# A change to a kernel

A Trainium2 kernel in raw Bass. Each change is traced through the code before it is run; then its result is given, and at the end why.

## The inputs

From the reference program:

~~~python
kernel_name = 'mk_gnn_ffn_d1_gnn_r32_f92a8b'
_drawn_inputs = setup_inputs
def setup_inputs(seed: int=0):
    np.random.seed(seed)
    _w = jnp.asarray
    def _rec_inputs():
        import jax
        import jax.numpy as jnp
        _gk = jax.random.key(seed)
        x = -0.0003019 + 1 * jax.random.normal(jax.random.fold_in(_gk, 1), (10000, 1024), jnp.float32)
        src = jax.random.randint(jax.random.fold_in(_gk, 2), (5000,), 0, 10000, jnp.int32)
        dst = jnp.minimum((10000 * jax.random.uniform(jax.random.fold_in(_gk, 3), (5000,)) ** 2.0).astype(jnp.int32), 9999)
        _o = jnp.argsort(dst, stable=True)
        src = src[_o]
        dst = dst[_o]
        return (x, src, dst)
    x, src, dst = _rec_inputs()
    def _L0_gnn_setup():
        import jax, jax.numpy as jnp
        import numpy as np
        N = 625
        E = 10000
        D_IN = 1024
        D_OUT = 1024
        key = jax.random.key(seed)
        k1, k2, k3, k4 = jax.random.split(key, 4)
        x = jax.random.normal(k1, (N, D_IN), dtype=jnp.float32)
        edge_index = jax.random.randint(k2, (2, E), 0, N, dtype=jnp.int64)
        W = jax.random.normal(k3, (D_OUT, D_IN), dtype=jnp.float32) * (1.0 / np.sqrt(D_IN))
        b = jax.random.normal(k4, (D_OUT,), dtype=jnp.float32) * 0.01
        return {'x': x, 'edge_index': edge_index, 'W': W, 'b': b}
    _L0_gnn_all = _L0_gnn_setup()
    _L0_gnn_in = {k: v for k, v in _L0_gnn_all.items() if k in ('W', 'b')}
    del _L0_gnn_all
    def _L0_ffn_setup():
        import jax, jax.numpy as jnp
        import numpy as np
        B, S, D = (8, 128, 1024)
        E, R, K = (6, 16, 2)
        key = jax.random.key(seed)
        ks = jax.random.split(key, 9)
        sc = 0.02
        return {'x': jax.random.normal(ks[0], (B, S, D), jnp.float32), 'base_W': jax.random.normal(ks[1], (D, D), jnp.float32) * sc, 'base_b': jax.random.normal(ks[2], (D,), jnp.float32) * sc, 'shared_A': jax.random.normal(ks[3], (R, D), jnp.float32) * sc, 'shared_B': jax.random.normal(ks[4], (D, R), jnp.float32) * sc, 'routed_A': jax.random.normal(ks[5], (E, R, D), jnp.float32) * sc, 'routed_B': jax.random.normal(ks[6], (E, D, R), jnp.float32) * sc, 'router_W': jax.random.normal(ks[7], (E, D), jnp.float32) * sc, 'router_b': jax.random.normal(ks[8], (E,), jnp.float32) * sc}
    _L0_ffn_all = _L0_ffn_setup()
    _L0_ffn_in = {k: v for k, v in _L0_ffn_all.items() if k in ('base_W', 'base_b', 'shared_A', 'shared_B', 'routed_A', 'routed_B', 'router_W', 'router_b')}
    del _L0_ffn_all
    return {'x': x, 'src': src, 'dst': dst, 'L0_gnn_W': _L0_gnn_in['W'], 'L0_gnn_b': _L0_gnn_in['b'], 'L0_ffn_base_W': _L0_ffn_in['base_W'], 'L0_ffn_base_b': _L0_ffn_in['base_b'], 'L0_ffn_shared_A': _L0_ffn_in['shared_A'], 'L0_ffn_shared_B': _L0_ffn_in['shared_B'], 'L0_ffn_routed_A': _L0_ffn_in['routed_A'], 'L0_ffn_routed_B': _L0_ffn_in['routed_B'], 'L0_ffn_router_W': _L0_ffn_in['router_W'], 'L0_ffn_router_b': _L0_ffn_in['router_b']}
def setup_inputs(seed=0):
    import zlib
    import numpy as np
    out = dict(_drawn_inputs(seed))
    spreads = {}
    factors = {'L0_gnn_b': 7.577,
     'L0_ffn_base_b': 4.218,
     'L0_ffn_router_W': 7.87,
     'L0_ffn_router_b': 200.0}
    for name, (base, spread) in spreads.items():
        noise = np.random.default_rng([zlib.crc32(name.encode()), seed]).standard_normal(out[name].shape)
        drawn = base * np.exp(spread * noise) if base else spread * noise
        out[name] = jnp.asarray(drawn.astype(out[name].dtype))
    for name, factor in factors.items():
        out[name] = (out[name] * factor).astype(out[name].dtype)
    return out
~~~

## The kernel

This version passes the check below. Parts that the changes do not touch are left out, as marked.

~~~python
from contextlib import ExitStack
import concourse.bass as bass
from concourse import mybir
F32 = mybir.dt.float32
F32R = mybir.dt.float32r
BF16 = mybir.dt.bfloat16
I32 = mybir.dt.int32
U32 = mybir.dt.uint32
ALU = mybir.AluOpType
ACT = mybir.ActivationFunctionType
AX = mybir.AxisListType
P = 128
N = 10000
D = 1024
E = 5000
TILES = -(-N // P)
NPAD = TILES * P
CHUNKS = -(-E // P)
EPAD = CHUNKS * P
KB = D // P
HALF = 512
EXPERTS, RANK, TOPK = 6, 16, 2
ROUTED = RANK
LOGITS = RANK * (EXPERTS + 1)
HCOLS = LOGITS + EXPERTS
KLOW = LOGITS + 1
LN_EPS = 1e-5
GATE_EPS = 1e-6
GROUP = HALF // TILES
GROUPS = -(-CHUNKS // GROUP)
SPILLW = D + 1
FAR = 20000
class Chain:
    def __init__(self, sem, per):
        self.sem, self.per, self.tile, self.at = sem, per, 0, 0
    def start(self, tile):
        self.tile, self.at = tile, 0
    def link(self, eng, ins):
        self.at += 1
        ins.then_inc(self.sem, 1)
        eng.wait_ge(self.sem, self.tile * self.per + self.at)
    def end(self):
        assert self.at == self.per, (self.at, self.per)
class Step:
    def __init__(self, k, q):
        self.k, self.q, self.i = k, q, 2 * k + q
    def has(self, a):
        return not isinstance(self.i, int) or 0 <= self.i + a < TILES
    def tile(self, a):
        return self.i + a
    def par(self, a):
        return (self.q + a) % 2
    def half(self, a):
        return self.k + (self.q + a) // 2
def pipeline(eng, body, first, last):
    a, b = 2, TILES - 2
    b -= (b - a) % 2
    for i in range(first, a):
        body(Step(i // 2, i % 2))
    with eng.Fori(a // 2, b // 2) as k:
        body(Step(k, 0))
        body(Step(k, 1))
    for i in range(b, last + 1):
        body(Step(i // 2, i % 2))
def gnn_ffn(nc, x, src, dst, w_t, b, base_t, a_t, b_low, router_b, out, deg_dram, spill_dram):
    with ExitStack() as ctx:
        def sem(name):
            return ctx.enter_context(nc.semaphore(name))
        def bank(name):
            return ctx.enter_context(nc.psum_tensor(name, [P, HALF], F32))
# ... lines 71 to 73 left out
        def place(name, shape, dt, offset=None):
            n = size[dt]
            for s in shape[1:]:
                n *= s
            here = at[0] if offset is None else offset
            if offset is None:
                at[0] += -(-n // 32) * 32
            return nc.alloc_sbuf_tensor_at(name, shape, dt, offset=here), here
        def sb(name, shape, dt, offset=None):
            return place(name, shape, dt, offset)[0]
# ... lines 84 to 91 left out
        a_raw = sb("a_raw", [P, KB, HCOLS], F32, o)
        bl_hi = sb("bl_hi", [KLOW, D], F32R)
        bl_lo, o = place("bl_lo", [KLOW, D], F32R)
        bl_raw = sb("bl_raw", [KLOW, D], F32, o)
        shared_at = at[0]
        u_hi = sb("u_hi", [P, KB, P], F32R)
        u_lo = sb("u_lo", [P, KB, P], F32R)
        z_hi = sb("z_hi", [P, KB, P], F32R)
        z_lo = sb("z_lo", [P, KB, P], F32R)
        z = sb("z", [P, D], F32)
        y = [sb(f"y{q}", [P, D], F32) for q in range(2)]
        g_hi = sb("g_hi", [P, D], F32R)
        g_lo = sb("g_lo", [P, D], F32R)
        u = sb("u", [P, SPILLW], F32)
        xg = sb("xg", [P, D], F32)
        shared_end = at[0]
        xb = [sb(f"xb{q}", [P, D], F32) for q in range(2)]
        b_rows = sb("b_rows", [P, D], F32)
        ident = sb("ident", [P, P], F32)
        iota = sb("iota", [P, P], F32)
        sel = sb("sel", [P, P], F32R)
        rb_rows = sb("rb_rows", [P, EXPERTS], F32)
        before = sb("before", [P, EXPERTS, EXPERTS], F32)
        slot_row = sb("slot_row", [P, TILES], U32)
        slot_node = sb("slot_node", [P, TILES], F32)
        deg_col = sb("deg_col", [P, TILES], F32)
        tick = sb("tick", [P, 1], F32)
        tick_pool = sb("tick_pool", [P, 1], F32)
        row_now = sb("row_now", [P, 1], U32)
        neg_half = sb("neg_half", [P, 4], F32)
        pin = sb("pin", [P, 4], F32)
        pw = sb("pw", [P, 4], F32)
        st = sb("st", [P, 4, 6], F32)
        mv = sb("mv", [P, 2, 2], F32)
        scale = sb("scale", [P, 2], F32)
        shift = sb("shift", [P, 2], F32)
        dis = [sb(f"dis{q}", [P, 1], F32) for q in range(2)]
        ds = sb("ds", [P, 1], F32)
        sty = sb("sty", [P, 2, 6], F32)
        mvy = sb("mvy", [P, 2], F32)
        piny = sb("piny", [P, 1], F32)
        rstdy = sb("rstdy", [P, 1], F32)
        lg = sb("lg", [P, EXPERTS], F32)
        lg_max = sb("lg_max", [P, 1], F32)
        ex = sb("ex", [P, EXPERTS], F32)
        ex_sum = sb("ex_sum", [P, 1], F32)
        gate = sb("gate", [P, EXPERTS], F32)
        above = sb("above", [P, EXPERTS, EXPERTS], F32)
        tied = sb("tied", [P, EXPERTS, EXPERTS], F32)
        place_of = sb("place_of", [P, EXPERTS], F32)
        wt = sb("wt", [P, EXPERTS], F32)
        wt_sum = sb("wt_sum", [P, 1], F32)
        hs = sb("hs", [P, KLOW], F32)
        hs_hi = sb("hs_hi", [KLOW, P], F32R)
        hs_lo = sb("hs_lo", [KLOW, P], F32R)
# ... lines 147 to 181 left out
        ctx.enter_context(nc.sbuf_tensor("slab", [P, slab // 4 + 16], F32))
# ... lines 183 to 201 left out
        edge_chain = sem("edge_chain")
        row_copied, stats_ok, rstd_ok, scales_ok = (sem("row_copied"), sem("stats_ok"),
                                                    sem("rstd_ok"), sem("scales_ok"))
        g_ok, g_hi_ok, g_lo_ok, self_ok, self_full = (sem("g_ok"), sem("g_hi_ok"), sem("g_lo_ok"),
                                                      sem("self_ok"), sem("self_full"))
        sum_done, u_ok, ut_done, u_hi_ok, u_lo_ok = (sem("sum_done"), sem("u_ok"), sem("ut_done"),
                                                     sem("u_hi_ok"), sem("u_lo_ok"))
        prep_chain = sem("prep_chain")
# ... lines 210 to 227 left out
        spill_keys_done, spill_same_ok, spill_sum_done, spill_sum_ok = (
            sem("spill_keys_done"), sem("spill_same_ok"), sem("spill_sum_done"),
            sem("spill_sum_ok"))
        spill_added, spill_chain, spill_back, spill_pick = (
            sem("spill_added"), sem("spill_chain"), sem("spill_back"), sem("spill_pick"))
        def rows(t):
            return bass.ds(t * P, P)
        block = ctx.enter_context(nc.Block())
        @block.sync
        def _(sp):
            sp.dma_start(src_i[:], src.rearrange("(p c) -> p c", c=CHUNKS)).then_inc(edges_in, 16)
            sp.dma_start(dst_i[:], dst.rearrange("(p c) -> p c", c=CHUNKS)).then_inc(edges_in, 16)
            for k in range(KB):
                sp.dma_start(w_raw[:, k, :], w_t[k * P:(k + 1) * P, :]).then_inc(w_in[k], 16)
            for q in range(2):
                sp.dma_start(xb[q][:], x[q * P:(q + 1) * P, :]).then_inc(x_in[q], 16)
            sp.dma_start(b_rows[:], b.partition_broadcast(P)).then_inc(rows_in, 16)
            sp.dma_start(rb_rows[:], router_b.partition_broadcast(P)).then_inc(rows_in, 16)
            for k in range(KB):
                sp.dma_start(base_raw[:, k, :], base_t[k * P:(k + 1) * P, :]) \
                    .then_inc(base_in[k], 16)
            sp.dma_start(a_raw[:], a_t.rearrange("(k p) n -> p k n", p=P)).then_inc(a_in, 16)
            sp.dma_start(bl_raw[:], b_low).then_inc(bl_in, 16)
            sp.wait_ge(deg_ok, 1)
            sp.dma_start(deg_dram.rearrange("(t p) a -> t (p a)", p=P), deg_t[:]) \
                .then_inc(deg_stored, 16)
            def step(s):
                if s.has(-2):
                    sp.wait_ge(out_ok, 2 * (s.tile(-2) + 1))
                    sp.dma_start(out[rows(s.tile(-2)), :], y[s.par(-2)][:]).then_inc(out_stored, 16)
                if s.has(2):
                    sp.wait_ge(y_ok, 2 * (s.tile(0) + 1))
                    sp.dma_start(xb[s.par(2)][:], x[rows(s.tile(2)), :]) \
                        .then_inc(x_in[s.par(2)], 16)
            pipeline(sp, step, 0, TILES + 1)
            sp.wait_ge(deg_stored, 16)
            sp.wait_ge(out_stored, 16 * TILES)
        @block.gpsimd
        def _(pool):
            nc.gpsimd.memset(ident[:], 0.0).then_inc(zeroed, 1)
            nc.gpsimd.memset(low_b[:], 1.0).then_inc(zeroed, 1)
            nc.gpsimd.memset(before[:], 1.0).then_inc(zeroed, 1)
            nc.gpsimd.iota(iota_i[:], pattern=[[1, P]], base=0, channel_multiplier=0) \
                .then_inc(consts, 1)
            pool.wait_ge(zeroed, 3)
            nc.gpsimd.affine_select(out=ident[:], in_=ident[:], compare_op=ALU.not_equal, fill=1.0,
                                    base=0, pattern=[[-1, P]], channel_multiplier=1) \
                .then_inc(consts, 1)
            nc.gpsimd.affine_select(out=low_b[:], in_=low_b[:], compare_op=ALU.is_gt, fill=0.0,
                                    base=0, pattern=[[1, P]], channel_multiplier=-1) \
                .then_inc(consts, 1)
            nc.gpsimd.affine_select(out=before[:], in_=before[:], compare_op=ALU.is_gt, fill=0.0,
                                    base=0, pattern=[[1, EXPERTS], [-1, EXPERTS]],
                                    channel_multiplier=0).then_inc(consts, 1)
            nc.gpsimd.memset(ones_b[:], 1.0).then_inc(consts, 1)
            nc.gpsimd.memset(tick_pool[:], 1.0)
            nc.gpsimd.memset(ones[:], 1.0).then_inc(consts, 1)
            nc.gpsimd.memset(neg_half[:], -0.5).then_inc(consts, 1)
            nc.gpsimd.memset(pin[:], 1.0).then_inc(consts, 1)
            nc.gpsimd.memset(hs[:], 1.0).then_inc(consts, 1)
            for k in range(KB):
                pool.wait_ge(w_in[k], 16)
                pool.wait_ge(w_hi_ok, k + 1)
                nc.gpsimd.tensor_tensor(w_lo[:, k, :], w_raw[:, k, :], w_hi[:, k, :].bitcast(F32),
                                        ALU.subtract).then_inc(w_lo_ok, 1)
            for k in range(KB):
                pool.wait_ge(base_in[k], 16)
                pool.wait_ge(rest_hi_ok, k + 1)
                nc.gpsimd.tensor_tensor(base_lo[:, k, :], base_raw[:, k, :],
                                        base_hi[:, k, :].bitcast(F32), ALU.subtract) \
                    .then_inc(rest_lo_ok, 1)
            pool.wait_ge(a_in, 16)
            pool.wait_ge(bl_in, 16)
            pool.wait_ge(rest_hi_ok, KB + 2)
            nc.gpsimd.tensor_tensor(a_lo[:], a_raw[:], a_hi[:].bitcast(F32), ALU.subtract) \
                .then_inc(rest_lo_ok, 1)
            nc.gpsimd.tensor_tensor(bl_lo[:], bl_raw[:], bl_hi[:].bitcast(F32), ALU.subtract) \
                .then_inc(rest_lo_ok, 1)
            def gather(t):
                nc.gpsimd.tensor_copy(row_now[:], slot_row[:, bass.ds(t, 1)]).then_inc(row_copied, 1)
                nc.gpsimd.tensor_copy(pin[:, 2:3], deg_col[:, bass.ds(t, 1)]) \
                    .then_inc(row_copied, 1)
                pool.wait_ge(row_copied, 2 * (t + 1))
                nc.gpsimd.tensor_tensor(tick_pool[:], tick_pool[:], tick_pool[:], ALU.mult)
                nc.gpsimd.indirect_dma_start(
                    xg[:], None, x, bass.IndirectOffsetOnAxis(ap=row_now[:, 0:1], axis=0),
                    bounds_check=N - 1, oob_is_err=False).then_inc(rows_gathered, 16)
                nc.gpsimd.indirect_dma_start(
                    pin[:, 3:4], None, deg_dram,
                    bass.IndirectOffsetOnAxis(ap=row_now[:, 0:1], axis=0),
                    bounds_check=N - 1, oob_is_err=False).then_inc(degs_gathered, 16)
            pool.wait_ge(tables_ok, 1)
            pool.wait_ge(deg_stored, 16)
            spills = pool.value_load(spill_flag[0:1, 0:1], min_val=0, max_val=1)
            with pool.If(spills > 0):
                nc.gpsimd.iota(lane_i[:], pattern=[[0, 1]], base=0, channel_multiplier=1) \
                    .then_inc(spill_low_ok, 1)
                nc.gpsimd.memset(spill_low, 1.0).then_inc(spill_low_ok, 1)
                pool.wait_ge(spill_low_ok, 2)
                nc.gpsimd.affine_select(out=spill_low, in_=spill_low, compare_op=ALU.is_gt,
                                        fill=0.0, base=0, pattern=[[-1, P]],
                                        channel_multiplier=1).then_inc(spill_low_ok, 1)
                nc.gpsimd.memset(spill_ones, 1.0).then_inc(spill_low_ok, 1)
                pool.wait_ge(spill_keys_ok, 1)
                nc.gpsimd.memset(u[:], 0.0).then_inc(spill_zeroed, 1)
                nc.gpsimd.memset(xg[:], 0.0).then_inc(spill_zeroed, 1)
                pool.wait_ge(spill_zeroed, 2)
                with pool.Fori(0, TILES + 1) as t:
                    pool.dma_start(spill_dram[rows(t), :], u[:]).then_inc(spill_zero_ok, 16)
                pool.wait_ge(spill_zero_ok, 16 * (TILES + 1))
                pool.wait_ge(deg_stored, 16)
                with pool.Fori(0, CHUNKS) as c:
                    nc.gpsimd.tensor_copy(row_now[:], spill_row[:, bass.ds(c, 1)]) \
                        .then_inc(spill_copied, 1)
                    pool.wait_ge(spill_copied, c + 1)
                    nc.gpsimd.tensor_tensor(tick_pool[:], tick_pool[:], tick_pool[:], ALU.mult)
                    nc.gpsimd.indirect_dma_start(
                        xg[:], None, x, bass.IndirectOffsetOnAxis(ap=row_now[:, 0:1], axis=0),
                        bounds_check=N - 1, oob_is_err=False).then_inc(spill_in, 16)
                    nc.gpsimd.indirect_dma_start(
                        pin[:, 3:4], None, deg_dram,
                        bass.IndirectOffsetOnAxis(ap=row_now[:, 0:1], axis=0),
                        bounds_check=N - 1, oob_is_err=False).then_inc(spill_deg_in, 16)
                    pool.wait_ge(spill_deg_in, 16 * (c + 1))
                    pool.wait_ge(spill_var_ok, c + 1)
                    nc.gpsimd.tensor_tensor(pw[:], pin[:], neg_half[:], ALU.pow) \
                        .then_inc(spill_pow_ok, 1)
                    pool.wait_ge(spill_sum_ok, 2 * (c + 1))
                    nc.gpsimd.tensor_tensor(tick_pool[:], tick_pool[:], tick_pool[:], ALU.mult)
                    nc.gpsimd.indirect_dma_start(
                        spill_dram, bass.IndirectOffsetOnAxis(ap=target[:, 0:1], axis=0), u[:],
                        None, bounds_check=NPAD + P - 1, oob_is_err=True, compute_op=ALU.add) \
                        .then_inc(spill_added, 16)
                    pool.wait_ge(spill_added, 16 * (c + 1))
            nc.gpsimd.memset(xg[:], 0.0).then_inc(consts, 1)
            pool.wait_ge(consts, 10)
            gather(0)
            def step(s):
                if s.has(1):
                    n = s.tile(1)
                    pool.wait_ge(degs_gathered, 16 * (n + 1))
                    pool.wait_ge(stats_ok, n + 1)
                    if not (isinstance(n, int) and n == 0):
                        pool.wait_ge(scales_ok, n)
                        pool.wait_ge(sum_done, n)
                    nc.gpsimd.tensor_tensor(pw[:], pin[:], neg_half[:], ALU.pow) \
                        .then_inc(rstd_ok, 1)
                    pool.wait_ge(self_ok, 2 * (n + 1))
                    nc.gpsimd.tensor_tensor(tick_pool[:], tick_pool[:], tick_pool[:], ALU.mult)
                    with pool.If(spills > 0):
                        pool.dma_start(u[:], spill_dram[rows(n), :], accum_op=ALU.add) \
                            .then_inc(spill_back, 16)
                        pool.wait_ge(spill_back, 16 * (n + 1))
                    pool.sem_inc(self_full, 1)
                if s.has(2):
                    f = s.tile(2)
                    pool.wait_ge(g_hi_ok, f)
                    pool.wait_ge(g_lo_ok, 2 * f)
                    pool.wait_ge(rstd_ok, f)
                    gather(f)
                if s.has(0):
                    c = s.tile(0)
                    pool.wait_ge(ystats_ok, c + 1)
                    nc.gpsimd.tensor_tensor(rstdy[:], piny[:], neg_half[:, 0:1], ALU.pow) \
                        .then_inc(rstdy_ok, 1)
            pipeline(pool, step, -1, TILES - 1)
        @block.scalar
        def _(act):
            for k in range(KB):
                act.wait_ge(w_in[k], 16)
                nc.scalar.activation(w_hi[:, k, :], w_raw[:, k, :], ACT.Copy).then_inc(w_hi_ok, 1)
            for k in range(KB):
                act.wait_ge(base_in[k], 16)
                nc.scalar.activation(base_hi[:, k, :], base_raw[:, k, :], ACT.Copy) \
                    .then_inc(rest_hi_ok, 1)
            act.wait_ge(a_in, 16)
            nc.scalar.activation(a_hi[:], a_raw[:], ACT.Copy).then_inc(rest_hi_ok, 1)
            act.wait_ge(bl_in, 16)
            nc.scalar.activation(bl_hi[:], bl_raw[:], ACT.Copy).then_inc(rest_hi_ok, 1)
            def prepare(s):
                n = s.tile(1)
                first = isinstance(n, int) and n == 0
                act.wait_ge(scales_ok, n + 1)
                if not first:
                    act.wait_ge(ut_done, 2 * n)
                nc.scalar.activation(u[:, 0:D], xb[s.par(1)][:], ACT.Identity,
                                     bias=shift[:, 0:1], scale=scale[:, 0:1]).then_inc(self_ok, 1)
                nc.scalar.activation(u[:, D:D + 1], dis[s.par(1)][:], ACT.Copy) \
                    .then_inc(self_ok, 1)
                act.wait_ge(g_ok, n + 1)
                if not first:
                    act.wait_ge(sum_done, n)
                nc.scalar.activation(g_hi[:], xg[:], ACT.Copy).then_inc(g_hi_ok, 1)
            def step(s):
                if s.has(1):
                    prepare(s)
                if s.has(-1):
                    p = s.tile(-1)
                    for h in range(2):
                        act.wait_ge(zt_done, 2 * p + h + 1)
                        if h == 0 and s.has(-2):
                            act.wait_ge(second_done, 2 * p)
                        nc.scalar.activation(z_hi[:, 4 * h:4 * h + 4, :],
                                             bt[h][:].rearrange("p (k n) -> p k n", n=P),
                                             ACT.Copy).then_inc(z_hi_ok, 1)
                    act.wait_ge(logits_ok, p + 1)
                    nc.scalar.activation(ex[:], lg[:], ACT.Exp, accum_out=ex_sum[:]) \
                        .then_inc(exp_ok, 1)
                if s.has(1):
                    n = s.tile(1)
                    for h in range(2):
                        act.wait_ge(ut_done, 2 * n + h + 1)
                        if h == 0 and s.has(0):
                            act.wait_ge(first_done, 2 * n)
                        nc.scalar.activation(u_hi[:, 4 * h:4 * h + 4, :],
                                             bt[h][:].rearrange("p (k n) -> p k n", n=P),
                                             ACT.Copy).then_inc(u_hi_ok, 1)
                if s.has(-1):
                    p = s.tile(-1)
                    act.wait_ge(hst_done, p + 1)
                    nc.scalar.activation(hs_hi[:], bm[0:KLOW, 0:P], ACT.Copy).then_inc(hs_hi_ok, 1)
            pipeline(act, step, -1, TILES)
        @block.tensor
        def _(pe):
            pe.wait_ge(hot_ok, 1)
            pe.wait_ge(consts, 9)
            for c in range(CHUNKS):
                last = nc.tensor.matmul(bo[0][0:TILES, c:c + 1], hot_tile[:, c, :], ones_b[:],
                                        start=True, stop=True)
            last.then_inc(counts_done, 1)
            pe.wait_ge(hot_ok, 2)
            for c in range(CHUNKS):
                nc.tensor.matmul(bh[0:TILES, 0:P], hot_tile[:, c, :], hot_local[:, c, :],
# ... lines 461 to 485 left out
            pe.wait_ge(tables_ok, 1)
            spills = pe.value_load(spill_flag[0:1, 0:1], min_val=0, max_val=1)
            with pe.If(spills > 0):
                pe.wait_ge(spill_low_ok, 4)
                with pe.Fori(0, CHUNKS) as c:
                    pe.wait_ge(spill_diag_ok, c + 1)
                    nc.tensor.matmul(bm[:, 0:P], spill_ones, spill_diag, start=True, stop=True) \
# ... lines 493 to 500 left out
            def product(ps, hi, lo, m_hi, m_lo, n, ends):
                for k in range(KB):
                    nc.tensor.matmul(ps, hi[:, k, :], m_hi[:, k, n], start=(k == 0), stop=False)
                    nc.tensor.matmul(ps, hi[:, k, :], m_lo[:, k, n], start=False, stop=False)
                    last = nc.tensor.matmul(ps, lo[:, k, :], m_hi[:, k, n], start=False,
                                            stop=(ends and k == KB - 1))
                return last
            def transposes(of, done):
                for h in range(2):
                    for k in range(4):
                        last = nc.tensor.transpose(bt[h][:, k * P:(k + 1) * P],
                                                   of[:, (4 * h + k) * P:(4 * h + k + 1) * P],
                                                   ident[:])
                    last.then_inc(done, 1)
            def step(s):
                if s.has(0):
                    c = s.tile(0)
                    pe.wait_ge(u_hi_ok, 2 * (c + 1))
                    pe.wait_ge(u_lo_ok, 2 * (c + 1))
                    if not s.has(-1):
                        pe.wait_ge(w_hi_ok, KB)
                        pe.wait_ge(w_lo_ok, KB)
# ... lines 523 to 526 left out
                if s.has(-1):
                    p = s.tile(-1)
# ... lines 529 to 533 left out
                if s.has(-1):
                    p = s.tile(-1)
                    pe.wait_ge(z_hi_ok, 2 * (p + 1))
                    pe.wait_ge(z_lo_ok, 2 * (p + 1))
                    if not s.has(-2):
                        pe.wait_ge(rest_hi_ok, KB + 2)
                        pe.wait_ge(rest_lo_ok, KB + 2)
# ... lines 541 to 544 left out
                if s.has(1):
                    n = s.tile(1)
                    pe.wait_ge(g_hi_ok, n + 1)
                    pe.wait_ge(g_lo_ok, 2 * (n + 1))
                    if s.has(-2):
                        pe.wait_ge(hs_lo_ok, s.tile(-1))
                    for h in range(2):
                        half = slice(h * HALF, (h + 1) * HALF)
                        nc.tensor.matmul(bt[h][:], sel[:], g_hi[:, half], start=True, stop=False)
                        nc.tensor.matmul(bt[h][:], sel[:], g_lo[:, half], start=False, stop=True)
                    nc.tensor.matmul(bm[:, HALF - 2:HALF - 1], sel[:].bitcast(F32), pw[:, 3:4],
                                     start=True, stop=True).then_inc(sum_done, 1)
                if s.has(-1):
                    if s.has(-2):
                        pe.wait_ge(out_ok, 2 * s.tile(-1))
                    product(bo[0][:], z_hi, z_lo, base_hi, base_lo, slice(0, HALF), False)
                if s.has(1):
                    pe.wait_ge(u_ok, s.tile(1) + 1)
                    transposes(u, ut_done)
                if s.has(-1):
                    p = s.tile(-1)
# ... lines 566 to 578 left out
        def _(dve):
            edge = Chain(edge_chain, 10 ** 6)
            edge.start(0)
            def link(ins):
                edge.link(dve, ins)
# ... lines 584 to 594 left out
            def hot(o, of, width):
                return nc.vector.tensor_tensor(
                    o, of.unsqueeze(2).to_broadcast([P, CHUNKS, width]),
                    iota[:, 0:width].unsqueeze(1).to_broadcast([P, CHUNKS, width]), ALU.is_equal)
# ... lines 599 to 649 left out
            dve.wait_ge(tables_ok, 1)
            spills = dve.value_load(spill_flag[0:1, 0:1], min_val=0, max_val=1)
            with dve.If(spills > 0):
                spill = Chain(spill_chain, 6)
                link(nc.vector.scalar_tensor_tensor(parts[:, 1, :], parts[:, 0, :], float(P),
# ... lines 655 to 667 left out
                nc.vector.tensor_scalar(spill_row[:], parts[:, 3, :], float(FAR), None, ALU.add) \
                    .then_inc(spill_keys_ok, 1)
                with dve.Fori(0, CHUNKS) as c:
                    spill.start(c)
                    spill.link(dve, nc.vector.tensor_copy(key_now[:], spill_key[:, bass.ds(c, 1)]))
# ... lines 673 to 675 left out
                    for h in range(2):
                        ins = nc.vector.bn_stats(st[:, h, :], xg[:, h * HALF:(h + 1) * HALF])
                    spill.link(dve, ins)
                    nc.vector.memset(tick[:], 0.0)
# ... lines 680 to 684 left out
                    spill.link(dve, nc.vector.tensor_tensor(scale[:, 1:2], pw[:, 1:2], pw[:, 3:4],
                                                            ALU.mult))
                    nc.vector.tensor_scalar(u[:, 0:D], xg[:], mv[:, 1, 0:1], scale[:, 1:2],
                                            ALU.subtract, ALU.mult)
                    nc.vector.tensor_copy(u[:, D:D + 1], pw[:, 3:4]).then_inc(spill_v_ok, 1)
# ... lines 690 to 692 left out
                    dve.wait_ge(spill_same_ok, c + 1)
                    spill.link(dve, nc.vector.tensor_tensor(spill_diag, same, spill_low, ALU.mult))
                    spill.link(dve, nc.vector.tensor_reduce(earlier[:], spill_diag, AX.X, ALU.add))
                    spill.end()
                    pick = Chain(spill_pick, 5)
                    pick.start(c)
                    pick.link(dve, nc.vector.tensor_scalar(earlier[:], earlier[:], 0.5, None,
                                                           ALU.is_lt))
                    pick.link(dve, nc.vector.scalar_tensor_tensor(
                        earlier[:], key_now[:], 0.0, earlier[:], ALU.is_ge, ALU.mult))
                    pick.link(dve, nc.vector.tensor_scalar(key_now[:], key_now[:], lane[:],
                                                           float(NPAD), ALU.subtract,
                                                           ALU.subtract))
                    pick.link(dve, nc.vector.tensor_tensor(key_now[:], key_now[:], earlier[:],
                                                           ALU.mult))
                    nc.vector.tensor_scalar(target[:], key_now[:], lane[:], float(NPAD), ALU.add,
                                            ALU.add).then_inc(spill_sum_ok, 1)
                    dve.wait_ge(spill_sum_done, c + 1)
                    for h in range(2):
                        nc.vector.tensor_copy(u[:, h * HALF:(h + 1) * HALF], bt[h][:])
                    pick.link(dve, nc.vector.tensor_copy(u[:, D:D + 1], bh[:, 0:1]))
                    pick.end()
                    nc.vector.memset(tick[:], 0.0).then_inc(spill_sum_ok, 1)
            prep = Chain(prep_chain, 6)
            sums_c = Chain(sum_chain, 1)
            yc = Chain(y_chain, 3)
            route = Chain(route_chain, 12)
            def prepare(s):
                n = s.tile(1)
                prep.start(n)
                xt = xb[s.par(1)]
                dve.wait_ge(x_in[s.par(1)], 16 * (s.half(1) + 1))
                for h in range(2):
                    prep.link(dve, nc.vector.bn_stats(st[:, h, :], xt[:, h * HALF:(h + 1) * HALF]))
                dve.wait_ge(rows_gathered, 16 * (n + 1))
                for h in range(2):
                    prep.link(dve, nc.vector.bn_stats(st[:, 2 + h, :],
                                                      xg[:, h * HALF:(h + 1) * HALF]))
                nc.vector.memset(tick[:], 0.0)
                nc.vector.bn_aggr(mv[:, 0, :], st[:, 0:2, :].rearrange("p a b -> p (a b)"))
                prep.link(dve, nc.vector.bn_aggr(mv[:, 1, :],
                                                 st[:, 2:4, :].rearrange("p a b -> p (a b)")))
                nc.vector.tensor_scalar(pin[:, 0:2], mv[:, :, 1], LN_EPS, None, ALU.add) \
                    .then_inc(stats_ok, 1)
                dve.wait_ge(rstd_ok, n + 1)
                if s.has(0):
                    dve.wait_ge(self_ok, 2 * n)
                prep.link(dve, nc.vector.tensor_tensor(scale[:], pw[:, 0:2], pw[:, 2:4], ALU.mult))
                nc.vector.tensor_copy(dis[s.par(1)][:], pw[:, 2:3])
                nc.vector.scalar_tensor_tensor(shift[:], mv[:, :, 0], -1.0, scale[:], ALU.mult,
                                               ALU.mult).then_inc(scales_ok, 1)
                prep.end()
                dve.wait_ge(scales_ok, n + 1)
                nc.vector.tensor_scalar(xg[:], xg[:], scale[:, 1:2], shift[:, 1:2], ALU.mult,
                                        ALU.add).then_inc(g_ok, 1)
                if s.has(0):
                    dve.wait_ge(sum_done, n)
                nc.vector.tensor_scalar(sel[:], iota[:], slot_node[:, bass.ds(n, 1)], None,
                                        ALU.is_equal).then_inc(g_lo_ok, 1)
                dve.wait_ge(g_hi_ok, n + 1)
                nc.vector.tensor_tensor(g_lo[:], xg[:], g_hi[:].bitcast(F32), ALU.subtract) \
                    .then_inc(g_lo_ok, 1)
            def low_parts(s, a, hi, lo, hi_ok, lo_ok):
                for h in range(2):
                    dve.wait_ge(hi_ok, 2 * s.tile(a) + h + 1)
                    nc.vector.tensor_tensor(lo[:, 4 * h:4 * h + 4, :],
                                            bt[h][:].rearrange("p (k n) -> p k n", n=P),
                                            hi[:, 4 * h:4 * h + 4, :].bitcast(F32),
                                            ALU.subtract).then_inc(lo_ok, 1)
            def finish(s):
                t = s.tile(-2)
                for h in range(2):
                    half = slice(h * HALF, (h + 1) * HALF)
                    dve.wait_ge(second_done, 2 * t + h + 1)
                    yh = y[s.par(-2)][:, half]
                    nc.vector.tensor_tensor(yh, bo[h][:], yh, ALU.add).then_inc(out_ok, 1)
            def make_y(s):
                c = s.tile(0)
                yc.start(c)
                if s.has(-2):
                    dve.wait_ge(out_stored, 16 * (c - 1))
                for h in range(2):
                    half = slice(h * HALF, (h + 1) * HALF)
                    dve.wait_ge(first_done, 2 * c + h + 1)
                    nc.vector.scalar_tensor_tensor(y[s.par(0)][:, half], bg[h][:], dis[s.par(0)][:],
                                                   xb[s.par(0)][:, half], ALU.mult, ALU.add) \
                        .then_inc(y_ok, 1)
                    dve.wait_ge(y_ok, 2 * c + h + 1)
                    yc.link(dve, nc.vector.bn_stats(sty[:, h, :], y[s.par(0)][:, half]))
                nc.vector.memset(tick[:], 0.0)
                yc.link(dve, nc.vector.bn_aggr(mvy[:], sty[:].rearrange("p a b -> p (a b)")))
                nc.vector.tensor_scalar(piny[:], mvy[:, 1:2], LN_EPS, None, ALU.add) \
                    .then_inc(ystats_ok, 1)
                yc.end()
            def make_z(s):
                c = s.tile(0)
                dve.wait_ge(rstdy_ok, c + 1)
                nc.vector.tensor_scalar(z[:], y[s.par(0)][:], mvy[:, 0:1], rstdy[:], ALU.subtract,
                                        ALU.mult).then_inc(z_ok, 1)
            def choose(s):
                p = s.tile(-1)
# ... lines 794 to 819 left out
                    .then_inc(route_last, 1)
                nc.vector.tensor_copy(hs[:, 0:ROUTED], bh[:, 0:ROUTED])
                dve.wait_ge(route_last, p + 1)
                nc.vector.tensor_tensor(
                    hs[:, ROUTED:LOGITS].rearrange("p (e r) -> p e r", r=RANK),
                    bh[:, ROUTED:LOGITS].rearrange("p (e r) -> p e r", r=RANK),
                    wt[:].unsqueeze(2).to_broadcast([P, EXPERTS, RANK]), ALU.mult) \
                    .then_inc(hs_ok, 1)
            def add_sum(s):
                n = s.tile(1)
                sums_c.start(n)
                dve.wait_ge(self_full, n + 1)
                dve.wait_ge(sum_done, n + 1)
                sums_c.link(dve, nc.vector.tensor_scalar(
                    ds[:], bm[:, HALF - 2:HALF - 1], u[:, D:D + 1], dis[s.par(1)][:], ALU.add,
                    ALU.mult))
                for h in range(2):
                    half = slice(h * HALF, (h + 1) * HALF)
                    ins = nc.vector.tensor_tensor(u[:, half], bt[h][:], u[:, half], ALU.add)
                ins.then_inc(u_ok, 1)
                nc.vector.scalar_tensor_tensor(xb[s.par(1)][:], b_rows[:], ds[:], xb[s.par(1)][:],
                                               ALU.mult, ALU.add).then_inc(xb_ok, 1)
                sums_c.end()
            def step(s):
                if s.has(-2):
                    finish(s)
                if s.has(1):
                    prepare(s)
                if s.has(-1):
                    low_parts(s, -1, z_hi, z_lo, z_hi_ok, z_lo_ok)
                if s.has(0):
                    dve.wait_ge(xb_ok, s.tile(0) + 1)
                    make_y(s)
                if s.has(-1):
                    choose(s)
                if s.has(1):
                    if not s.has(0):
                        dve.wait_ge(rows_in, 32)
                    add_sum(s)
                if s.has(0):
                    make_z(s)
                if s.has(1):
                    low_parts(s, 1, u_hi, u_lo, u_hi_ok, u_lo_ok)
                if s.has(-1):
                    p = s.tile(-1)
                    dve.wait_ge(hs_hi_ok, p + 1)
                    nc.vector.tensor_tensor(hs_lo[:], bm[0:KLOW, 0:P], hs_hi[:].bitcast(F32),
                                            ALU.subtract).then_inc(hs_lo_ok, 1)
            pipeline(dve, step, -1, TILES + 1)
def kernel(x, src, dst, L0_gnn_W, L0_gnn_b, L0_ffn_base_W, L0_ffn_base_b, L0_ffn_shared_A,
           L0_ffn_shared_B, L0_ffn_routed_A, L0_ffn_routed_B, L0_ffn_router_W, L0_ffn_router_b):
    import numpy as np
    import concourse.bacc as bacc
    from concourse.bass_utils import run_bass_kernel_spmd
    def padded(a, n, fill):
        p = np.full((n,) + a.shape[1:], fill, a.dtype)
        p[:a.shape[0]] = a
        return p
# ... lines 878 to 894 left out
    aps = [nc.dram_tensor(n, v.shape, mybir.dt.from_np(v.dtype), kind="ExternalInput").ap()
           for n, v in arrays.items()]
    out = nc.dram_tensor("out", (NPAD, D), F32, kind="ExternalOutput").ap()
    deg = nc.dram_tensor("deg", (NPAD, 1), F32).ap()
    spill = nc.dram_tensor("spill", (NPAD + P, SPILLW), F32).ap()
# ... lines 900 to 903 left out
~~~

## The check

Each version is built for the chip and then run in the instruction-level simulator with its race detector on. The run must end, and the outputs must be finite and agree with the reference within bounds. A version can fail by a data race, a semaphore race, a deadlock, NaN or inf, wrong values, a read of memory that it has not written, or a refusal by the build. The simulator fills memory that was never written with NaN and refuses most reads of bytes that still belong to an earlier tile. The race detector takes semaphore waits and drains, with what follows from them, as order. Queue order serves between TensorE's matmuls and transposes, except in the row-tile case below; on another engine it does not order a compute instruction's write after an earlier compute instruction's read, whatever the distance. It also counts as data races, when nothing orders them, two engines on one PSUM bank and 32-partition quadrant, reads included; two matmuls from different row tiles of one tiling mode into one bank and quadrant; and two Pool instructions in which different Q7 cores both read or both write the same 16 partitions, the cores being counted from each operand's start partition. A wait on an engine's compute instruction covers its earlier compute instructions. Most reads of SBUF or PSUM bytes last written under another tensor's name are refused, padding included.

## Change 1, to the kernel above

~~~diff
--- before.py
+++ after.py
@@ -116,7 +116,7 @@
         slot_node = sb("slot_node", [P, TILES], F32)
         deg_col = sb("deg_col", [P, TILES], F32)
         tick = sb("tick", [P, 1], F32)
-        tick_pool = sb("tick_pool", [P, 1], F32)
+        tick_pool = sb("tick_pool", [P, 4], F32)
         row_now = sb("row_now", [P, 1], U32)
         neg_half = sb("neg_half", [P, 4], F32)
         pin = sb("pin", [P, 4], F32)
@@ -264,6 +264,9 @@
             sp.wait_ge(out_stored, 16 * TILES)
         @block.gpsimd
         def _(pool):
+            def carry_wait(n):
+                nc.gpsimd.tensor_tensor(tick_pool[:, n:n + 1], neg_half[:, 0:1],
+                                        neg_half[:, 0:1], ALU.mult)
             nc.gpsimd.memset(ident[:], 0.0).then_inc(zeroed, 1)
             nc.gpsimd.memset(low_b[:], 1.0).then_inc(zeroed, 1)
             nc.gpsimd.memset(before[:], 1.0).then_inc(zeroed, 1)
@@ -280,7 +283,6 @@
                                     base=0, pattern=[[1, EXPERTS], [-1, EXPERTS]],
                                     channel_multiplier=0).then_inc(consts, 1)
             nc.gpsimd.memset(ones_b[:], 1.0).then_inc(consts, 1)
-            nc.gpsimd.memset(tick_pool[:], 1.0)
             nc.gpsimd.memset(ones[:], 1.0).then_inc(consts, 1)
             nc.gpsimd.memset(neg_half[:], -0.5).then_inc(consts, 1)
             nc.gpsimd.memset(pin[:], 1.0).then_inc(consts, 1)
@@ -308,7 +310,7 @@
                 nc.gpsimd.tensor_copy(pin[:, 2:3], deg_col[:, bass.ds(t, 1)]) \
                     .then_inc(row_copied, 1)
                 pool.wait_ge(row_copied, 2 * (t + 1))
-                nc.gpsimd.tensor_tensor(tick_pool[:], tick_pool[:], tick_pool[:], ALU.mult)
+                carry_wait(0)
                 nc.gpsimd.indirect_dma_start(
                     xg[:], None, x, bass.IndirectOffsetOnAxis(ap=row_now[:, 0:1], axis=0),
                     bounds_check=N - 1, oob_is_err=False).then_inc(rows_gathered, 16)
@@ -340,7 +342,7 @@
                     nc.gpsimd.tensor_copy(row_now[:], spill_row[:, bass.ds(c, 1)]) \
                         .then_inc(spill_copied, 1)
                     pool.wait_ge(spill_copied, c + 1)
-                    nc.gpsimd.tensor_tensor(tick_pool[:], tick_pool[:], tick_pool[:], ALU.mult)
+                    carry_wait(1)
                     nc.gpsimd.indirect_dma_start(
                         xg[:], None, x, bass.IndirectOffsetOnAxis(ap=row_now[:, 0:1], axis=0),
                         bounds_check=N - 1, oob_is_err=False).then_inc(spill_in, 16)
@@ -353,7 +355,7 @@
                     nc.gpsimd.tensor_tensor(pw[:], pin[:], neg_half[:], ALU.pow) \
                         .then_inc(spill_pow_ok, 1)
                     pool.wait_ge(spill_sum_ok, 2 * (c + 1))
-                    nc.gpsimd.tensor_tensor(tick_pool[:], tick_pool[:], tick_pool[:], ALU.mult)
+                    carry_wait(2)
                     nc.gpsimd.indirect_dma_start(
                         spill_dram, bass.IndirectOffsetOnAxis(ap=target[:, 0:1], axis=0), u[:],
                         None, bounds_check=NPAD + P - 1, oob_is_err=True, compute_op=ALU.add) \
@@ -372,19 +374,21 @@
                         pool.wait_ge(sum_done, n)
                     nc.gpsimd.tensor_tensor(pw[:], pin[:], neg_half[:], ALU.pow) \
                         .then_inc(rstd_ok, 1)
-                    pool.wait_ge(self_ok, 2 * (n + 1))
-                    nc.gpsimd.tensor_tensor(tick_pool[:], tick_pool[:], tick_pool[:], ALU.mult)
-                    with pool.If(spills > 0):
-                        pool.dma_start(u[:], spill_dram[rows(n), :], accum_op=ALU.add) \
-                            .then_inc(spill_back, 16)
-                        pool.wait_ge(spill_back, 16 * (n + 1))
-                    pool.sem_inc(self_full, 1)
                 if s.has(2):
                     f = s.tile(2)
                     pool.wait_ge(g_hi_ok, f)
                     pool.wait_ge(g_lo_ok, 2 * f)
                     pool.wait_ge(rstd_ok, f)
                     gather(f)
+                if s.has(1):
+                    n = s.tile(1)
+                    pool.wait_ge(self_ok, 2 * (n + 1))
+                    carry_wait(3)
+                    with pool.If(spills > 0):
+                        pool.dma_start(u[:], spill_dram[rows(n), :], accum_op=ALU.add) \
+                            .then_inc(spill_back, 16)
+                        pool.wait_ge(spill_back, 16 * (n + 1))
+                    pool.sem_inc(self_full, 1)
                 if s.has(0):
                     c = s.tile(0)
                     pool.wait_ge(ystats_ok, c + 1)
@@ -407,6 +411,10 @@
             def prepare(s):
                 n = s.tile(1)
                 first = isinstance(n, int) and n == 0
+                act.wait_ge(g_ok, n + 1)
+                if not first:
+                    act.wait_ge(sum_done, n)
+                nc.scalar.activation(g_hi[:], xg[:], ACT.Copy).then_inc(g_hi_ok, 1)
                 act.wait_ge(scales_ok, n + 1)
                 if not first:
                     act.wait_ge(ut_done, 2 * n)
@@ -414,13 +422,7 @@
                                      bias=shift[:, 0:1], scale=scale[:, 0:1]).then_inc(self_ok, 1)
                 nc.scalar.activation(u[:, D:D + 1], dis[s.par(1)][:], ACT.Copy) \
                     .then_inc(self_ok, 1)
-                act.wait_ge(g_ok, n + 1)
-                if not first:
-                    act.wait_ge(sum_done, n)
-                nc.scalar.activation(g_hi[:], xg[:], ACT.Copy).then_inc(g_hi_ok, 1)
             def step(s):
-                if s.has(1):
-                    prepare(s)
                 if s.has(-1):
                     p = s.tile(-1)
                     for h in range(2):
@@ -430,6 +432,9 @@
                         nc.scalar.activation(z_hi[:, 4 * h:4 * h + 4, :],
                                              bt[h][:].rearrange("p (k n) -> p k n", n=P),
                                              ACT.Copy).then_inc(z_hi_ok, 1)
+                if s.has(1):
+                    prepare(s)
+                if s.has(-1):
                     act.wait_ge(logits_ok, p + 1)
                     nc.scalar.activation(ex[:], lg[:], ACT.Exp, accum_out=ex_sum[:]) \
                         .then_inc(exp_ok, 1)
@@ -717,7 +722,7 @@
             sums_c = Chain(sum_chain, 1)
             yc = Chain(y_chain, 3)
             route = Chain(route_chain, 12)
-            def prepare(s):
+            def prepare_scales(s):
                 n = s.tile(1)
                 prep.start(n)
                 xt = xb[s.par(1)]
@@ -745,6 +750,8 @@
                 dve.wait_ge(scales_ok, n + 1)
                 nc.vector.tensor_scalar(xg[:], xg[:], scale[:, 1:2], shift[:, 1:2], ALU.mult,
                                         ALU.add).then_inc(g_ok, 1)
+            def prepare_low(s):
+                n = s.tile(1)
                 if s.has(0):
                     dve.wait_ge(sum_done, n)
                 nc.vector.tensor_scalar(sel[:], iota[:], slot_node[:, bass.ds(n, 1)], None,
@@ -844,9 +851,11 @@
                 if s.has(-2):
                     finish(s)
                 if s.has(1):
-                    prepare(s)
+                    prepare_scales(s)
                 if s.has(-1):
                     low_parts(s, -1, z_hi, z_lo, z_hi_ok, z_lo_ok)
+                if s.has(1):
+                    prepare_low(s)
                 if s.has(0):
                     dve.wait_ge(xb_ok, s.tile(0) + 1)
                     make_y(s)
~~~

### Trace

1. The hunks in order.
 - `tick_pool` goes from [P,1] to [P,4]. Both sizes pad to 32 bytes, so no later address moves.
 - New `carry_wait(n)`: Pool mult from `neg_half[:, 0:1]` into `tick_pool[:, n:n+1]`, with no increment.
 - The unincremented `memset(tick_pool)` is removed.
 - Four tick instructions become `carry_wait(0)` to `carry_wait(3)`, in gather, the spill loop (two) and the self step.
 - Pool step: the `self_ok` wait, spill add and `self_full` increment move behind `gather(f)`.
 - ACT `prepare`: `g_hi` from `xg` moves ahead of the two writes of `u`.
 - ACT step: `prepare` moves behind the `z_hi` copies and ahead of the exp.
 - DVE `prepare` splits. `prepare_low` (`sel`, `g_lo`) now follows `low_parts` for z.

2. Is `neg_half` written before `carry_wait` reads it? `memset(neg_half[:], -0.5).then_inc(consts, 1)` is the writer. The main path has `pool.wait_ge(consts, 10)` before `gather(0)`. The spill path comes earlier, but `pool.wait_ge(spill_low_ok, 2)` waits on later Pool instructions, and such a wait covers the memset. `tick_pool` itself is no longer read in the printed code, so the lost memset leaves no unwritten read. The `consts` count is iota 1, three selects 4, `ones_b` 5, `ones` 6, `neg_half` 7, `pin` 8, `hs` 9, `xg` 10. PE's wait for 9 and Pool's for 10 still match. Operands are fp32 in SBUF, one column each, on the same partitions, so each Q7 core keeps its own 16.

3. Do repeated writes of one column of `tick_pool` race, given that no increment is attached? Column 0: gather(t+1) first waits `row_copied` for 2(t+2), incremented by copies issued after the `carry_wait(0)` of gather(t), so the earlier write is covered. Column 3: between two uses the next step runs `gather`, with its own `row_copied` wait. Where gather is absent (n = 78, step 77), the previous column 3 write was in step 76. Pool then issues the pow of n = 78 with `rstd_ok`; DVE waits `rstd_ok` 79, then gives `scales_ok` 79, ACT gives `self_ok` 158, and Pool waits 158. That covers it. Column 1: `spill_copied` c+1. Column 2: the next trip's `spill_copied` wait. All ordered.

4. Pool now gathers before waiting on `self_ok`. What did that wait guard? Take step -1, n = 0, f = 1: waits `degs_gathered` 16, `stats_ok` 1, pow gives `rstd_ok` 1; then `g_hi_ok` 1, `g_lo_ok` 2, `rstd_ok` 1, gather(1).
 - `row_now`: read by both DMAs of gather(0). The degree DMA is awaited directly; the row DMA through DVE's `rows_gathered` 16, which precedes `stats_ok` 1.
 - `pin[:, 2:3]` and `pin[:, 3:4]`: read by the pow, closed by `rstd_ok` 1.
 - `xg`: read by ACT for `g_hi` (`g_hi_ok` 1) and by DVE for `g_lo` (`g_lo_ok` 2); DVE's scaling is earlier on that queue and covered.
 The `u` activations do not touch any of these. A middle trip, i = 10: n = 11, f = 12, waits 12, 24, 12, all for tile 11. Last gather: i = 76, f = 78.

5. Does the delayed `self_full` close a cycle? At i = 10, DVE's `add_sum` waits `self_full` 12. Pool first needs `g_lo_ok` 24 from `prepare_low`, which DVE issues before `make_y` and `add_sum`. It also needs `self_ok` 24: ACT needs `g_ok` 12, `sum_done` 11, `scales_ok` 12 and `ut_done` 22, the last being PE's previous step. Pool's `ystats_ok` 11 comes from `make_y`, before `add_sum`. No loop there.

6. ACT now runs `z_hi` first. It waits `zt_done` 2p+1 with p = 9. Lines 523 to 533 of PE, which issue the first product and the z transposes, are partly left out; the printed wait there is `u_hi_ok`/`u_lo_ok` for tile 10, given in the previous step, and z of tile 9 was made by DVE in the previous step. `second_done` 18 belongs to tile 8. The printed part shows no need for tile 11's `g_hi` or `u`. DVE's `prepare_scales` needs `rstd_ok` 12, whose Pool waits include `scales_ok` 11 and `sum_done` 11, both past. Then `low_parts` needs `z_hi_ok` 19 and 20, which ACT no longer places behind `prepare`. `prepare_low` needs `g_hi_ok` 12; ACT reaches it after `z_hi`. The exp waits `logits_ok`, which DVE gives in `choose` behind a PE product that needs `z_lo_ok`, already given. PE's sum matmuls wait `g_lo_ok` 24, satisfied without `add_sum`. The order is acyclic. `p` is bound in the earlier `has(-1)` block, under the same condition as the exp.

7. Buffers in the reordered ACT `prepare`. `g_hi` is rewritten after `g_ok` n+1, which covers DVE's previous `g_lo` read, and after `sum_done` n for PE's reads. `u` is rewritten after `ut_done` 2n; the DVE adds and the scalar read of `u[:, D:D+1]` precede `u_ok` and so the transposes. `scale` and `shift` are read later than before: could DVE overwrite them? `dve.wait_ge(self_ok, 2 * n)` stands before the next `scale` write. `xb` is altered by `add_sum` only after `self_full`, which follows `self_ok`. For n = 0 both ACT writes still come after DVE's first `scales_ok`/`g_ok`, behind `tables_ok`, so any setup tensor laid over the shared region is guarded by the same two waits; its layout is left out.

8. DVE split. `g_lo` reads `xg`, written by the same engine: `dve.wait_ge(g_hi_ok, n + 1)` follows ACT's wait on `g_ok`, and this supplies the completion that the Trainium skill (VectorE: DVE Perf Modes) says queue order alone does not give. `sel` and `g_lo` are rewritten behind `sum_done` n; at n = 0 no sum matmul came before. `n` is rebound in `prepare_low`, and `prep` has exactly ended earlier: 2+2+1+1 = 6 links.

9. PSUM. The banks `bt[h]` carry z transposes, then sums, then u transposes. `low_parts` no longer follows `g_lo_ok`, so do the sum matmuls still stay off banks being read? PE itself waits `z_hi_ok` 2(p+1) and `z_lo_ok` 2(p+1) before it issues them. For step 0, which has no p, the `u_hi_ok`/`u_lo_ok` waits at `has(0)` cover the readers; in step -1 the `g_lo_ok` 2 wait covers DVE's earlier reads. ACT and DVE reads of one `bt[h]` remain split by `hi_ok`. For `bm[:, HALF-2]`, the previous `ds` read precedes `u_ok`, which PE awaited, and `hs_lo_ok` p covers the other readers. This agrees with the PSUM Partial Sum Buffer page of the Trainium skill, which asks for guarding by bank and quadrant.

10. Could a wait be met by foreign increments? `self_ok` comes from ACT alone in the main loop; its next pair needs `scales_ok` n+2, hence `rstd_ok` n+2, which Pool gives only after its own `self_ok` 2(n+1) wait. `scales_ok` n+2 needs `self_ok` 2(n+1), issued after ACT's later wait. `g_lo_ok` has one producer. No ambiguity appears.

11. Weighing: no ordered access loses its wait, no cycle was found, and values are unchanged since `tick_pool` feeds nothing. The riskiest new access is gather(f) overwriting `xg` and `pin` before `self_ok`; `pool.wait_ge(g_lo_ok, 2 * f)` with `g_hi_ok` and `rstd_ok` closes it. The residual doubt is in the omitted PE and `choose` lines. The forecast is a pass.

Verdict before the run: it passes the check (chance of passing: 88 in 100).

### Result

The version passed the check.

## Why change 1 passed

A near version failed with a data race:

~~~text
RaceCondition: Single-core race (core 0)
READ(tick_pool_84) without proper synchronization with prior op WRITE(tick_pool_84) which is Pool instruction #46, but this READ is only synchronized with Pool instructions through #45.
Prior Instruction I-416 :  PL TensorTensor wait:S[row_copied]>=4 out=[dt.float32@tick_pool_84_set:[[1, 128], [1, 1]]] in=[dt.float32@tick_pool_84_set:[[1, 128], [1, 1]], dt.float32@tick_pool_84_set:[[1, 128], [1, 1]]] op=AluOpType.mult 
Current Instruction I-424 :  PL TensorTensor wait:S[self_ok]>=2 out=[dt.float32@tick_pool_84_set:[[1, 128], [1, 1]]] in=[dt.float32@tick_pool_84_set:[[1, 128], [1, 1]], dt.float32@tick_pool_84_set:[[1, 128], [1, 1]]] op=AluOpType.mult 
~~~

From that version to this one (the hunks that bear on the fault; 3 others are left out):

~~~diff
--- before.py
+++ after.py
@@ -117,5 +117,5 @@
         deg_col = sb("deg_col", [P, TILES], F32)
         tick = sb("tick", [P, 1], F32)
-        tick_pool = sb("tick_pool", [P, 1], F32)
+        tick_pool = sb("tick_pool", [P, 4], F32)
         row_now = sb("row_now", [P, 1], U32)
         neg_half = sb("neg_half", [P, 4], F32)
@@ -265,4 +265,7 @@
         @block.gpsimd
         def _(pool):
+            def carry_wait(n):
+                nc.gpsimd.tensor_tensor(tick_pool[:, n:n + 1], neg_half[:, 0:1],
+                                        neg_half[:, 0:1], ALU.mult)
             nc.gpsimd.memset(ident[:], 0.0).then_inc(zeroed, 1)
             nc.gpsimd.memset(low_b[:], 1.0).then_inc(zeroed, 1)
@@ -309,5 +311,5 @@
                     .then_inc(row_copied, 1)
                 pool.wait_ge(row_copied, 2 * (t + 1))
-                nc.gpsimd.tensor_tensor(tick_pool[:], tick_pool[:], tick_pool[:], ALU.mult)
+                carry_wait(0)
                 nc.gpsimd.indirect_dma_start(
                     xg[:], None, x, bass.IndirectOffsetOnAxis(ap=row_now[:, 0:1], axis=0),
@@ -382,5 +384,5 @@
                     n = s.tile(1)
                     pool.wait_ge(self_ok, 2 * (n + 1))
-                    nc.gpsimd.tensor_tensor(tick_pool[:], tick_pool[:], tick_pool[:], ALU.mult)
+                    carry_wait(3)
                     with pool.If(spills > 0):
                         pool.dma_start(u[:], spill_dram[rows(n), :], accum_op=ALU.add) \
~~~

The easiest place to break was the Pool tick. In the kernel before the change, the self step's tick stood before `gather(f)`. The `row_copied` wait in gather covered it. The next self step's `self_ok` wait covered gather's tick, because the pow issued after gather started the chain `rstd_ok`, `scales_ok`, `self_ok`.

The change moves the self step behind `gather(f)`. In step -1, gather(1) waits `row_copied` for 4 and issues its tick. Pool then waits `self_ok` for 2, whose chain began at the pow issued before gather(1), so it says nothing about that tick. In the near version both ticks read and wrote the one column of `tick_pool`. The message names that pair: I-416 with `row_copied>=4`, I-424 with `self_ok>=2`, "only synchronized with Pool instructions through #45". The rule that a Pool read needs a wait or an explicit drain after an earlier Pool write is the check's; the message names the pair that lacked it.

Here `carry_wait` reads only `neg_half[:, 0:1]`, written once and covered by `pool.wait_ge(consts, 10)`. Gather writes column 0 and the self step column 3, so the pair shares no bytes. Rewrites of column 0 are ordered by the next `row_copied` wait; those of column 3 by that wait too, or by the pow-to-`self_ok` chain at n = 78.

On a chip. No chip run of this version is shown, and a pass in the simulator leaves that open.

The trace in hindsight. The forecast was right. Steps 2 and 3 decided it: `tick_pool` is no longer read, `neg_half` is written under a covered wait, and each column's rewrite has an order. Step 3 did not spell out the pair that the near version broke, gather's tick against the self step's. Its column analysis closes it all the same, while step 11 ranked `xg` and `pin` as riskier. Recounted: `consts` reaches 10, the last gather is f = 78, `prep` has 6 links. Steps 6 and 7 rested partly on left-out lines: PE's products and transposes, and the layout over the shared region. The pass settles those doubts for the simulator run only.

To carry over. When a Pool instruction that only carries a wait is moved past another that shares its scratch tile, check whether the later one's semaphore chain starts after the earlier one; if not, they must share no written bytes, or a wait or an explicit drain must order them.
